# Pool-engine max-splitting and causal-mask code in the attention phase: subtraction from a zero tile in place of scaling, fewer waits, and a small instruction ahead of each mask

A Trainium2 kernel in raw Bass, reviewed for correctness before it was run.

## The reference

~~~python
import numpy as np
import jax
import jax.numpy as jnp
def _softmax(x, axis=-1):
    return jax.nn.softmax(x, axis=axis)
def _gelu(x):
    return jax.nn.gelu(x, approximate=True)
def _silu(x):
    return jax.nn.silu(x)
def _sigmoid(x):
    return jax.nn.sigmoid(x)
def _layernorm(x, axis=-1, eps=1e-05):
    m = jnp.mean(x, axis=axis, keepdims=True)
    v = jnp.var(x, axis=axis, keepdims=True)
    return (x - m) / jnp.sqrt(v + eps)
def _scatter_add(tgt, idx, src, axis=0):
    return tgt.at[idx].add(src)
def _segment_sum(src, seg, n):
    return jax.ops.segment_sum(src, seg, n)
kernel_name = 'mk_macaron_d1_jaxref_r8_68ff08'
def setup_inputs(seed: int=0):
    np.random.seed(seed)
    _w = jnp.asarray
    def _L0_attn_setup():
        import jax, jax.numpy as jnp
        import numpy as np
        D_MODEL = 128
        N_HEADS = 16
        D_K = D_MODEL // N_HEADS
        THETA = 10000.0
        def _rope(x, pos):
            half = D_K // 2
            inv_freq = THETA ** (-jnp.arange(0, half, dtype=jnp.float32) * 2.0 / D_K)
            ang = pos[:, None].astype(jnp.float32) * inv_freq[None, :]
            cos, sin = (jnp.cos(ang), jnp.sin(ang))
            x1, x2 = (x[..., 0::2], x[..., 1::2])
            r1 = x1 * cos - x2 * sin
            r2 = x1 * sin + x2 * cos
            out = jnp.stack([r1, r2], axis=-1).reshape(x.shape)
            return out
        key = jax.random.key(seed)
        ks = jax.random.split(key, 5)
        b, s = (4, 256)
        sc = 1.0 / np.sqrt(D_MODEL)
        return {'x': jax.random.normal(ks[0], (b, s, D_MODEL), dtype=jnp.float32), 'Wq': jax.random.normal(ks[1], (D_MODEL, D_MODEL), dtype=jnp.float32) * sc, 'Wk': jax.random.normal(ks[2], (D_MODEL, D_MODEL), dtype=jnp.float32) * sc, 'Wv': jax.random.normal(ks[3], (D_MODEL, D_MODEL), dtype=jnp.float32) * sc, 'Wo': jax.random.normal(ks[4], (D_MODEL, D_MODEL), dtype=jnp.float32) * sc}
    _L0_attn_in = _L0_attn_setup()
    def _L0_ffn_setup():
        import jax, jax.numpy as jnp
        import numpy as np
        B, S, D, F, E = (4, 256, 128, 512, 8)
        LN_EPS = 1e-05
        key = jax.random.key(seed)
        ks = jax.random.split(key, 6)
        sc = 0.02
        return {'x': jax.random.normal(ks[0], (B, S, D), dtype=jnp.float32), 'Wr': jax.random.normal(ks[1], (D, E), dtype=jnp.float32) * sc, 'br': jnp.zeros((E,), jnp.float32), 'ln_g': jnp.ones((D,), jnp.float32), 'ln_b': jnp.zeros((D,), jnp.float32), 'W1': jax.random.normal(ks[2], (E, D, F), dtype=jnp.float32) * sc, 'b1': jnp.zeros((E, F), jnp.float32), 'W2': jax.random.normal(ks[3], (E, F, D), dtype=jnp.float32) * sc, 'b2': jnp.zeros((E, D), jnp.float32)}
    _L0_ffn_in = _L0_ffn_setup()
    _d = {'L0_attn_x': _L0_attn_in['x'], 'L0_attn_Wq': _L0_attn_in['Wq'], 'L0_attn_Wk': _L0_attn_in['Wk'], 'L0_attn_Wv': _L0_attn_in['Wv'], 'L0_attn_Wo': _L0_attn_in['Wo'], 'L0_ffn_Wr': _L0_ffn_in['Wr'], 'L0_ffn_br': _L0_ffn_in['br'], 'L0_ffn_ln_g': _L0_ffn_in['ln_g'], 'L0_ffn_ln_b': _L0_ffn_in['ln_b'], 'L0_ffn_W1': _L0_ffn_in['W1'], 'L0_ffn_b1': _L0_ffn_in['b1'], 'L0_ffn_W2': _L0_ffn_in['W2'], 'L0_ffn_b2': _L0_ffn_in['b2']}
    _x0 = _d['L0_attn_x']
    _d['L0_attn_x'] = jax.random.normal(jax.random.fold_in(jax.random.key(seed), 1), (4, 1024, 128), dtype=_x0.dtype)
    del _x0
    return _d
def reference(L0_attn_x, L0_attn_Wq, L0_attn_Wk, L0_attn_Wv, L0_attn_Wo, L0_ffn_Wr, L0_ffn_br, L0_ffn_ln_g, L0_ffn_ln_b, L0_ffn_W1, L0_ffn_b1, L0_ffn_W2, L0_ffn_b2):
    def _L0_attn_ref(x, Wq, Wk, Wv, Wo):
        import jax, jax.numpy as jnp
        import numpy as np
        D_MODEL = 128
        N_HEADS = 16
        D_K = D_MODEL // N_HEADS
        THETA = 10000.0
        def _rope(x, pos):
            half = D_K // 2
            inv_freq = THETA ** (-jnp.arange(0, half, dtype=jnp.float32) * 2.0 / D_K)
            ang = pos[:, None].astype(jnp.float32) * inv_freq[None, :]
            cos, sin = (jnp.cos(ang), jnp.sin(ang))
            x1, x2 = (x[..., 0::2], x[..., 1::2])
            r1 = x1 * cos - x2 * sin
            r2 = x1 * sin + x2 * cos
            out = jnp.stack([r1, r2], axis=-1).reshape(x.shape)
            return out
        b, s, _ = x.shape
        pos = jnp.arange(s)
        def split_heads(t):
            return t.reshape(b, s, N_HEADS, D_K).transpose(0, 2, 1, 3).reshape(b * N_HEADS, s, D_K)
        q = split_heads(x @ Wq.T)
        k = split_heads(x @ Wk.T)
        v = split_heads(x @ Wv.T)
        q = _rope(q, pos)
        k = _rope(k, pos)
        score = jnp.einsum('bqd,bkd->bqk', q, k)
        causal = jnp.tril(jnp.ones((s, s), dtype=bool))
        score = jnp.where(causal[None], score, -jnp.inf)
        attn = jax.nn.softmax(score / jnp.sqrt(jnp.float32(D_K)), axis=-1)
        out = jnp.einsum('bqk,bkd->bqd', attn, v)
        out = out.reshape(b, N_HEADS, s, D_K).transpose(0, 2, 1, 3).reshape(b, s, D_MODEL)
        return out @ Wo.T
    def _L0_ffn_ref(x, Wr, br, ln_g, ln_b, W1, b1, W2, b2):
        import jax, jax.numpy as jnp
        import numpy as np
        B, S, D, F, E = (4, 256, 128, 512, 8)
        LN_EPS = 1e-05
        tokens_shape = x.shape[:-1]
        xt = x.reshape(-1, x.shape[-1])
        router_logits = xt @ Wr + br
        router_probs = jax.nn.softmax(router_logits, axis=-1)
        gates = jnp.max(router_probs, axis=-1, keepdims=True)
        idx = jnp.argmax(router_probs, axis=-1)
        onehot = jax.nn.one_hot(idx, E, dtype=xt.dtype)
        mu = jnp.mean(xt, axis=-1, keepdims=True)
        var = jnp.mean(jnp.square(xt - mu), axis=-1, keepdims=True)
        xn = (xt - mu) * jax.lax.rsqrt(var + LN_EPS) * ln_g + ln_b
        h = jnp.einsum('te,td,edf->tf', onehot, xn, W1) + b1[idx]
        h = jax.nn.relu(h)
        y = jnp.einsum('te,tf,efd->td', onehot, h, W2) + b2[idx]
        y = y * gates
        return y.reshape(tokens_shape + (y.shape[-1],))
    x = L0_attn_x
    x = x + 0.5 * _L0_ffn_ref(_layernorm(x, axis=-1), L0_ffn_Wr, L0_ffn_br, L0_ffn_ln_g, L0_ffn_ln_b, L0_ffn_W1, L0_ffn_b1, L0_ffn_W2, L0_ffn_b2)
    x = x + _L0_attn_ref(_layernorm(x, axis=-1), L0_attn_Wq, L0_attn_Wk, L0_attn_Wv, L0_attn_Wo)
    x = x + 0.5 * _L0_ffn_ref(_layernorm(x, axis=-1), L0_ffn_Wr, L0_ffn_br, L0_ffn_ln_g, L0_ffn_ln_b, L0_ffn_W1, L0_ffn_b1, L0_ffn_W2, L0_ffn_b2)
    return x
_drawn_inputs = setup_inputs
def setup_inputs(seed=0):
    import zlib
    import numpy as np
    out = dict(_drawn_inputs(seed))
    spreads = {'L0_ffn_br': (0.0, 0.381),
     'L0_ffn_ln_g': (1.0, 0.6),
     'L0_ffn_ln_b': (0.0, 0.8),
     'L0_ffn_b1': (0.0, 0.8),
     'L0_ffn_b2': (0.0, 0.452)}
    factors = {'L0_ffn_Wr': 2.753, 'L0_ffn_W1': 4.869, 'L0_ffn_W2': 3.81}
    for name, (base, spread) in spreads.items():
        noise = np.random.default_rng([zlib.crc32(name.encode()), seed]).standard_normal(out[name].shape)
        drawn = base * np.exp(spread * noise) if base else spread * noise
        out[name] = jnp.asarray(drawn.astype(out[name].dtype))
    for name, factor in factors.items():
        out[name] = (out[name] * factor).astype(out[name].dtype)
    return out
~~~

## The kernel before

This version passed the check below.

Parts that the change does not touch are left out, as marked.

~~~python
from contextlib import ExitStack, contextmanager
import numpy as np
import concourse.bass as bass
from concourse import mybir
F32 = mybir.dt.float32
BF16 = mybir.dt.bfloat16
U32 = mybir.dt.uint32
I32 = mybir.dt.int32
ALU = mybir.AluOpType
ACT = mybir.ActivationFunctionType
AX = mybir.AxisListType
B, S, D = 4, 1024, 128
H, DK = 16, 8
E, F = 8, 512
P = 128
NT = B * S // P
TB = S // P
FB = F // P
NS = NT + E
EPS = 1e-5
SCALE = DK ** -0.5
NEG = -1e30
QH = 4
NST = B * H // QH
RW = QH * DK
KINDS = 3
PR = KINDS * KINDS * DK
MR = KINDS
CH = 512
NCH = S // CH
CB = CH // P
RING = 3
CONST = {}
# ... lines 34 to 38 left out
CONST_W = _at
# ... lines 40 to 75 left out
def build(nc, x, WqT, WqsT, WkT, WksT, WvT, WoT, Wr, br, ln_g, ln_b, W1, b1, W2, b2, const, out, debug=None):
    ctx = ExitStack()
    with ctx:
        def sb(name, shape, dt=F32):
            return ctx.enter_context(nc.sbuf_tensor(name, shape, dt))
# ... lines 81 to 101 left out
        q_dram = nc.dram_tensor("q_split", (NST, KINDS * DK, NCH, QH, CH), BF16, kind="Internal").ap()
        k_dram = nc.dram_tensor("k_split", (NST, KINDS * DK, QH, S), BF16, kind="Internal").ap()
        sort_dram = [nc.dram_tensor(f"sorted{r}", (NS * P, D), F32, kind="Internal").ap() for r in range(2)]
        ysort_dram = [nc.dram_tensor(f"ysorted{r}", (NS * P, D), F32, kind="Internal").ap() for r in range(2)]
# ... lines 106 to 119 left out
def setup(nc, names):
    n = Names(names)
    with ExitStack() as ctx:
        zero = ctx.enter_context(nc.sbuf_tensor("zero", [P, 4 * D], F32))
        loaded = ctx.enter_context(nc.semaphore("setup_loaded"))
        const_loaded = ctx.enter_context(nc.semaphore("setup_const_loaded"))
        zeroed = ctx.enter_context(nc.semaphore("setup_zeroed"))
        cleared = ctx.enter_context(nc.semaphore("setup_cleared"))
# ... lines 128 to 151 left out
        def _(pool):
            nc.gpsimd.memset(zero[:, :], 0.0).then_inc(zeroed, 1)
            pool.wait_ge(zeroed, 1)
            for r in range(2):
                for k in range(NS // 4):
                    pool.dma_start(n.sort_dram[r][k * 4 * P:(k + 1) * 4 * P, :].rearrange("(p a) d -> p (a d)", a=4),
                                   zero[:, :]).then_inc(cleared, 16)
            pool.wait_ge(cleared, 16 * 2 * (NS // 4))
        @block.vector
# ... lines 161 to 166 left out
def store(nc, tok, out):
    with ExitStack() as ctx:
        stored = ctx.enter_context(nc.semaphore("stored"))
# ... lines 170 to 189 left out
def rsqrt(nc, dve, link, out, var, shifted, root, corr, square_ready, root_ready, turn):
    nc.vector.tensor_scalar(shifted[:, :], var, EPS, None, ALU.add).then_inc(square_ready, 1)
    dve.wait_ge(root_ready, turn)
    link(nc.vector.reciprocal(out[:, :], root[:, :]))
    link(nc.vector.tensor_tensor(corr[:, :], out[:, :], out[:, :], ALU.mult))
    link(nc.vector.tensor_tensor(corr[:, :], corr[:, :], shifted[:, :], ALU.mult))
    link(nc.vector.tensor_scalar(corr[:, :], corr[:, :], -0.5, 1.5, ALU.mult, ALU.add))
    link(nc.vector.tensor_tensor(out[:, :], out[:, :], corr[:, :], ALU.mult))
def root_of(nc, act, root, shifted, square_ready, root_ready, turn):
    act.wait_ge(square_ready, turn)
    nc.scalar.activation(root[:, :], shifted[:, :], ACT.Sqrt).then_inc(root_ready, 1)
def ffn(nc, names, r):
    n = Names(names)
    NCHK = NT // 4
    outer = ExitStack()
    with outer:
        def sb(name, shape, dt=F32):
            return outer.enter_context(nc.sbuf_tensor(f"f{r}_{name}", shape, dt))
# ... lines 208 to 219 left out
        with ExitStack() as ctx:
            def sem(name):
                return ctx.enter_context(nc.semaphore(f"f{r}_{name}"))
            psT = [ctx.enter_context(nc.psum_tensor(f"f{r}_psT{i}", [P, 512], F32)) for i in range(2)]
            psL = ctx.enter_context(nc.psum_tensor(f"f{r}_psL", [P, NT, E], F32))
            psR = ctx.enter_context(nc.psum_tensor(f"f{r}_psR", [P, NT, E], F32))
            psC = ctx.enter_context(nc.psum_tensor(f"f{r}_psC", [P, E], F32))
# ... lines 227 to 235 left out
            def _(dve):
# ... lines 237 to 239 left out
                rsqrt(nc, dve, link, n.rstd, n.mv[:, :, 1], shift, root, corr, square_ready, root_ready, 1)
                link(nc.vector.tensor_tensor(scale[:, :], n.rstd[:, :], n.rstd[:, :], ALU.mult))
                link(nc.vector.tensor_tensor(scale[:, :], scale[:, :], n.mv[:, :, 1], ALU.mult))
                rsqrt(nc, dve, link, rstd_u, scale[:, :], shift, root, corr, square_ready, root_ready, 2)
                link(nc.vector.tensor_tensor(inv_u[:, :], shift[:, :], rstd_u[:, :], ALU.mult))
                link(nc.vector.tensor_tensor(scale[:, :], n.rstd[:, :], rstd_u[:, :], ALU.mult))
                with steps(dve, 0, NT, 4) as t:
                    for k in range(4):
                        nc.vector.tensor_scalar(n.shared[:, ds(t + k, 1), :], n.tok[:, ds(t + k, 1), :],
                                                n.mv[:, ds(t + k, 1), 0], scale[:, ds(t + k, 1)],
                                                ALU.subtract, ALU.mult).then_inc(normed, 1)
                logit, other, rank = lg
                dve.wait_ge(logits_done, NT)
                link(nc.vector.tensor_tensor(logit[:, :, :], psL[:, :, :],
                                             inv_u[:, :].unsqueeze(2).to_broadcast([P, NT, E]), ALU.mult))
                link(nc.vector.tensor_tensor(logit[:, :, :], logit[:, :, :],
                                             n.brb[:, :].unsqueeze(1).to_broadcast([P, NT, E]), ALU.add))
                top, pick = small[4], small[5]
                link(nc.vector.reduce_max(top[:, :], logit[:, :, :], AX.X))
                topb = top[:, :].unsqueeze(2).to_broadcast([P, NT, E])
                link(nc.vector.tensor_tensor(other[:, :, :], logit[:, :, :], topb, ALU.is_equal))
                rampb = n.c("ramp").unsqueeze(1).to_broadcast([P, NT, E])
                link(nc.vector.tensor_tensor(other[:, :, :], other[:, :, :], rampb, ALU.mult))
                link(nc.vector.reduce_max(pick[:, :], other[:, :, :], AX.X))
                nc.vector.tensor_tensor(onehot[:, :, :], pick[:, :].unsqueeze(2).to_broadcast([P, NT, E]),
                                        rampb, ALU.is_equal).then_inc(onehot_ready, 1)
                nc.vector.tensor_tensor(logit[:, :, :], logit[:, :, :], topb, ALU.subtract).then_inc(shifted, 1)
                dve.wait_ge(ranks_done, 2)
                link(nc.vector.tensor_copy(cnt[:, :], psC[:, :]))
# ... lines 269 to 273 left out
                link(nc.vector.tensor_tensor(tri, n.c("tri").rearrange("p (a b) -> p a b", a=E),
                                             ntile[:, :].unsqueeze(1).to_broadcast([P, E, E]), ALU.mult))
                link(nc.vector.reduce_sum(first[:, :], tri, AX.X))
                link(nc.vector.scalar_tensor_tensor(rank[:, :, :],
                                                    first[:, :].unsqueeze(1).to_broadcast([P, NT, E]), float(P),
                                                    psR[:, :, :], ALU.mult, ALU.add))
                link(nc.vector.tensor_tensor(rank[:, :, :], rank[:, :, :], onehot[:, :, :], ALU.mult))
                link(nc.vector.reduce_sum(pick[:, :], rank[:, :, :], AX.X))
                nc.vector.tensor_copy(pos[:, :], pick[:, :]).then_inc(pos_ready, 1)
                link(nc.vector.tensor_tensor(first[:, :], first[:, :], ntile[:, :], ALU.add))
                link(nc.vector.tensor_tensor(te[0][:, :, :], first[0:1, :].unsqueeze(1).to_broadcast([1, NS, E]),
                                             n.c("tile", 1).unsqueeze(2).to_broadcast([1, NS, E]), ALU.is_le))
                link(nc.vector.reduce_sum(tef[:, :], te[0][:, :, :], AX.X))
                link(nc.vector.tensor_scalar(tef[:, :], tef[:, :], float(E - 1), None, ALU.min))
                link(nc.vector.tensor_copy(tile_expert[:, :], tef[:, :]))
                dve.wait_ge(exp_done, 1)
                link(nc.vector.reduce_sum(top[:, :], logit[:, :, :], AX.X))
                link(nc.vector.reciprocal(top[:, :], top[:, :]))
                link(nc.vector.tensor_scalar(half_gate[:, :], top[:, :], 0.5, None, ALU.mult))
            @block.tensor
            def _(pe):
# ... lines 295 to 320 left out
            def _(act):
# ... lines 322 to 329 left out
                nc.scalar.activation(lg[0][:, :, :], lg[0][:, :, :], ACT.Exp).then_inc(exp_done, 1)
            @block.gpsimd
            def _(pool):
                pool.wait_ge(pos_ready, 1)
                pool.wait_ge(normed, NT)
                for t in range(NT):
                    pool.indirect_dma_start(
                        out=n.sort_dram[r][:, :],
                        out_offset=bass.IndirectOffsetOnAxis(ap=pos[:, t:t + 1], axis=0),
                        in_=n.shared[:, t, :], in_offset=None).then_inc(scattered, 16)
                pool.wait_ge(scattered, 16 * NT)
        with ExitStack() as ctx:
            def sem(name):
                return ctx.enter_context(nc.semaphore(f"g{r}_{name}"))
            def psum(name, width=512):
                return ctx.enter_context(nc.psum_tensor(f"g{r}_{name}", [P, width], F32))
            xs = [ctx.enter_context(nc.sbuf_tensor(f"g{r}_xs{i}", [P, D], F32)) for i in range(4)]
            xsT = [ctx.enter_context(nc.sbuf_tensor(f"g{r}_xsT{i}", [P, P], F32)) for i in range(2)]
            hid = [ctx.enter_context(nc.sbuf_tensor(f"g{r}_hid{i}", [P, F], F32)) for i in range(2)]
            hidT = [ctx.enter_context(nc.sbuf_tensor(f"g{r}_hidT{i}", [P, F], F32)) for i in range(2)]
            ys = [ctx.enter_context(nc.sbuf_tensor(f"g{r}_ys{i}", [P, D], F32)) for i in range(4)]
# ... lines 351 to 444 left out
            def _(dve):
                def h_bias(t, k):
# ... lines 447 to 449 left out
                    nc.vector.tensor_tensor(hid[k % 2][:, :], psH[k % 2][:, :], n.b1b[:, ds(e * F, F)],
                                            ALU.add).then_inc(h_ready, 1)
                def y_bias(t, k):
                    e = dve.value_load(tile_expert[0:1, ds(t, 1)], min_val=0, max_val=E - 1)
# ... lines 454 to 456 left out
                    nc.vector.tensor_tensor(ys[k][:, :], psY[k % 2][:, :], n.b2b[:, ds(e * D, D)],
                                            ALU.add).then_inc(y_ready, 1)
                for t in range(6):
                    h_bias(t, t % 4)
# ... lines 461 to 470 left out
                for t in range(NT):
                    dve.wait_ge(gathered, 16 * NT if t == 0 else 0) if t == 0 else None
                    nc.vector.scalar_tensor_tensor(n.tok[:, t, :], n.shared[:, t, :], half_gate[:, t:t + 1],
                                                   n.tok[:, t, :], ALU.mult, ALU.add)
            @block.gpsimd
            def _(pool):
                def keep(t, k):
# ... lines 478 to 484 left out
                for t in range(NT):
                    pool.indirect_dma_start(
                        out=n.shared[:, t, :], out_offset=None, in_=n.ysort_dram[r][:, :],
                        in_offset=bass.IndirectOffsetOnAxis(ap=pos[:, t:t + 1], axis=0)).then_inc(gathered, 16)
                pool.wait_ge(gathered, 16 * NT)
def project(nc, names):
    n = Names(names)
    NC8 = B * NCH
    QB = H // QH
    with ExitStack() as ctx:
        def sb(name, shape, dt=F32):
            return ctx.enter_context(nc.sbuf_tensor(f"p_{name}", shape, dt))
        def psum(name):
            return ctx.enter_context(nc.psum_tensor(f"p_{name}", [P, CH], F32))
        def sem(name):
            return ctx.enter_context(nc.semaphore(f"p_{name}"))
        small = [sb(f"small{i}", [P, NT]) for i in range(3)]
        an = [sb(f"an{i}", [P, CB, D]) for i in range(2)]
        anT = [sb(f"anT{i}", [P, CH]) for i in range(2)]
        rot = [sb(f"rot{i}", [P, CH]) for i in range(2)]
# ... lines 505 to 517 left out
        def _(dve):
# ... lines 519 to 521 left out
            def normalise(g, k):
                wait(dve, turned, g - 1)
                for j in range(CB):
                    last = nc.vector.tensor_scalar(an[k][:, j, :], n.tok[:, ds(g * CB + j, 1), :],
                                                   n.mv[:, ds(g * CB + j, 1), 0], n.rstd[:, ds(g * CB + j, 1)],
                                                   ALU.subtract, ALU.mult)
                last.then_inc(normed, 1)
            def rotate(g, k):
                for i in range(2):
                    dve.wait_ge(proj_done[i], g + 1)
                    wait(dve, rest_done[i], g)
                    nc.vector.tensor_tensor(rot[i][:, :], psP[i][0][:, :], n.c("cos")[:, k * CH:(k + 1) * CH],
                                            ALU.mult)
                    nc.vector.tensor_tensor(tmp[i][:, :], psP[i][1][:, :], n.c("sin")[:, k * CH:(k + 1) * CH],
                                            ALU.mult).then_inc(rotated[i], 1)
            normalise(0, 0)
            normalise(1, 1)
# ... lines 539 to 550 left out
        def _(pe):
            def turn(g, k):
                pe.wait_ge(normed, g + 1)
                wait(pe, turned_copied, g)
                for j in range(CB):
                    last = nc.tensor.transpose(psA[:, j * P:(j + 1) * P], an[k][:, j, :], n.c("ident"))
                last.then_inc(turned, 1)
            def products(g, k):
# ... lines 559 to 565 left out
                wait(pe, v_copied, g)
                for j in range(CB):
                    last = nc.tensor.matmul(psV[:, j * P:(j + 1) * P], anT[k][:, j * P:(j + 1) * P],
                                            n.wproj[:, 4, :], start=True, stop=True)
# ... lines 570 to 584 left out
        def _(act):
# ... lines 586 to 590 left out
            def split(g, k):
                act.wait_ge(v_done, g + 1)
                nc.scalar.activation(n.vals[:, ds((g - k) * 2, QB), k * CB:(k + 1) * CB, :],
                                     psV[:, :].rearrange("p (j q r) -> p q j r", j=CB, q=QB),
                                     ACT.Copy).then_inc(v_copied, 1)
                for i in range(2):
# ... lines 597 to 614 left out
            split(NC8 - 1, 1)
        @block.gpsimd
        def _(pool):
            with steps(pool, 0, NC8, 1) as g:
                for i in range(2):
                    pool.wait_ge(rotated[i], g + 1)
                    nc.gpsimd.tensor_tensor(rot[i][:, :], rot[i][:, :], tmp[i][:, :], ALU.add).then_inc(summed[i], 1)
                for i in range(2):
                    pool.wait_ge(hi_done[i], g + 1)
                    nc.gpsimd.tensor_tensor(rest[i][:, :], rot[i][:, :], part[i][0][:, :],
                                            ALU.subtract).then_inc(rest_done[i], 1)
                for i in range(2):
                    pool.wait_ge(mid_done[i], g + 1)
                    nc.gpsimd.tensor_tensor(part[i][2][:, :], rest[i][:, :], part[i][1][:, :],
                                            ALU.subtract).then_inc(lo_done[i], 1)
        @block.sync
        def _(sp):
# ... lines 632 to 644 left out
def attention(nc, names):
    n = Names(names)
    units = []
    for ch in range(NCH):
        for j in range((ch + 1) * CB):
            q0 = max(j * P, ch * CH)
            units.append((ch, j, q0, (ch + 1) * CH - q0))
    UN = len(units)
    SC = UN * QH
    diagonal = [u for u, (ch, j, q0, w) in enumerate(units) if j * P == q0]
    half_start = [0, CB]
    half_end = [CB, UN]
    tiles = [((h, h + 1), i) for i in range(CB) for h in range(0, QH, 2)]
    HALF_TILES = len(tiles)
    tiles += [((h,), i) for i in range(CB, TB) for h in range(QH)]
    MT = len(tiles)
    def uses(first, last):
        found = []
        for u in range(UN):
            if not last:
                found += [(u, "tile", t) for t in range(u * MT // UN, (u + 1) * MT // UN)]
            if u == 1:
                found.append((u, "turn_max", 1))
            if u == 3 and not first:
                found.append((u, "turn_out", 1))
            if u == 5 and not last:
                found.append((u, "turn_max", 0))
            if u == 7:
                found.append((u, "turn_out", 0))
        return found
    before_loop = [(0, "tile", t) for t in range(MT // 2)] + [(0, "turn_max", 0)]
    before_loop += [(0, "tile", t) for t in range(MT // 2, MT)]
    USES = len(uses(False, False))
    def base(s, first):
        return len(before_loop) if first else len(before_loop) + len(uses(True, False)) + (s - 1) * USES
    PARITY = base(1, False) % 2
    assert USES % 2 == 0
    def q_col(h, q):
        return (q // CH * QH + h) * CH + q % CH
    with ExitStack() as ctx:
        def sb(name, shape, dt=F32):
            return ctx.enter_context(nc.sbuf_tensor(f"a_{name}", shape, dt))
        def psum(name, width):
            return ctx.enter_context(nc.psum_tensor(f"a_{name}", [P, width], F32))
        def sem(name):
            return ctx.enter_context(nc.semaphore(f"a_{name}"))
        qs = [sb(f"qs{i}", [PR + MR, QH * S], BF16) for i in range(RING)]
        ks = [sb(f"ks{i}", [PR + MR, QH * S], BF16) for i in range(RING)]
        vs = [sb(f"vs{i}", [P, TB, QH, 32]) for i in range(RING)]
        MP = KINDS * QH * CB
        prob = sb("prob", [P, RING, QH, CH])
        rowmax = sb("rowmax", [P, QH, TB])
        maxparts = sb("maxparts", [P, P], BF16)
        maxrest = [sb(f"maxrest{i}", [P, QH, CB]) for i in range(2)]
        maxT = [sb(f"maxT{i}", [MP, P], BF16) for i in range(2)]
        outT = sb("outT", [P, CH])
        recip = [sb(f"recip{i}", [P, CB, QH]) for i in range(NCH)]
        psST = [psum(f"psST{i}", CH) for i in range(3)]
        psS = [psum(f"psS{i}", 2 * CH) for i in range(2)]
        psO = psum("psO", CH)
        maxpart = maxparts[:, 0:MP].rearrange("p (k h i) -> p k h i", k=KINDS, h=QH)
        QB = H // QH
        (ring_init, v_ready, scored, use_done, use_read, exp_done, masked, pv_done, out_copied, split_done,
         maxT_ready, split_chain, out_read) = (sem(k) for k in (
             "ring_init", "v_ready", "scored", "use_done", "use_read", "exp_done", "masked", "pv_done",
             "out_copied", "split_done", "maxT_ready", "split_chain", "out_read"))
        stack_loaded = [sem(f"stack_loaded{i}") for i in range(RING)]
        max_loaded = [sem(f"max_loaded{i}") for i in range(2)]
        STACK_DMAS = 1 + KINDS
        block = ctx.enter_context(nc.Block())
        def run(eng, stage):
            stage(0, 0, 0, True, False)
            with eng.Fori(0, (NST - 4) // RING) as i:
                for k in range(1, RING + 1):
                    stage(i * RING + k, k % RING, i + k // RING, False, False)
            for s in range(NST - RING, NST):
                stage(s, s % RING, s // RING, False, s == NST - 1)
        @block.sync
        def _(sp):
            def load(s, r):
                wait(sp, scored, (s - RING + 1) * SC)
                sp.dma_start(ks[r][0:PR, :], n.k_dram[ds(s, 1), :, :, :].rearrange("s d h t -> (s d) (h t)")
                             .unsqueeze(0).to_broadcast([KINDS, KINDS * DK, QH * S])).then_inc(stack_loaded[r], 16)
                for kind in range(KINDS):
                    sp.dma_start(qs[r][kind * KINDS * DK:(kind + 1) * KINDS * DK, :],
                                 n.q_dram[ds(s, 1), kind * DK:(kind + 1) * DK, :, :, :]
                                 .rearrange("s d c h t -> (s d) (c h t)").unsqueeze(0)
                                 .to_broadcast([KINDS, DK, QH * S])).then_inc(stack_loaded[r], 16)
            def load_max(s, r, half):
                sp.wait_ge(maxT_ready, 2 * s + half + 1)
                sp.dma_start(qs[r][PR:PR + MR, half * QH * CH:(half + 1) * QH * CH],
                             maxT[half][:, :]).then_inc(max_loaded[half], 16)
            def stage(s, r, turn, first, last):
                if not first and not last and not (isinstance(s, int) and s + 2 >= NST):
                    load(s + 2, (r + 2) % RING)
                load_max(s, r, 1)
                if not last:
                    load_max(s + 1, (r + 1) % RING, 0)
            sp.wait_ge(ring_init, RING)
            load(0, 0)
            load(1, 1)
# ... lines 746 to 749 left out
        def _(pe):
# ... lines 751 to 767 left out
            def turn_max(s, half, index, ps):
                use(index)
                pe.wait_ge(split_done, 2 * s + half + 1)
                nc.tensor.transpose(ps[:, 0:P // 2].bitcast(BF16), maxparts[:, :], n.identb[:, :]).then_inc(use_done, 1)
            def turn_out(s, ch, index, ps):
                use(index)
                pe.wait_ge(out_copied, 2 * s + ch + 1)
                for b in range(CB):
                    last = nc.tensor.transpose(ps[:, b * P:(b + 1) * P], outT[:, b * P:(b + 1) * P], n.c("ident"))
                last.then_inc(use_done, 1)
# ... lines 778 to 786 left out
            def weigh(s, r, u):
# ... lines 788 to 795 left out
                for h in range(QH):
                    last = nc.tensor.matmul(psO[32 * h:32 * h + 32, c0:c0 + w], vs[r][:, j, h, :],
                                            prob[:, u % RING, h, 0:w], start=(j == 0),
                                            stop=(u + 1 in half_end))
                last.then_inc(pv_done, 1)
            def stage(s, r, turn, first, last):
                b, parity = base(s, first), base(0, True) % 2 if first else PARITY
                todo = list(enumerate(uses(first, last)))
                for u in range(UN):
                    if u >= 2:
                        weigh(s, r, u - 2)
                    elif not first:
                        weigh(s - 1, (r - 1) % RING, UN - 2 + u)
                    scores(s, r, u)
                    for k, (at, what, arg) in todo:
# ... lines 811 to 813 left out
                        if what == "tile":
                            tile((r + 1) % RING, turn + (r + 1) // RING, arg, b + k, ps)
                        elif what == "turn_max":
                            turn_max(s if arg else s + 1, arg, b + k, ps)
                        else:
                            turn_out(s - 1 if arg else s, arg, b + k, ps)
            for k, (_, what, arg) in enumerate(before_loop):
                if what == "tile":
                    tile(0, 0, arg, k, psS[k % 2])
                else:
                    turn_max(0, arg, k, psS[k % 2])
            run(pe, stage)
            weigh(NST - 1, (NST - 1) % RING, UN - 2)
            weigh(NST - 1, (NST - 1) % RING, UN - 1)
            end = base(NST - 1, False) + len(uses(False, True))
            turn_out(NST - 1, 1, end, psS[end % 2])
        @block.scalar
        def _(act):
            def exps(s, u):
                ch, j, q0, w = units[u]
                wait(act, pv_done, s * UN + u - 2)
                for h in range(QH):
                    act.wait_ge(scored, s * SC + u * QH + h + 1)
                    nc.scalar.activation(prob[:, u % RING, h, 0:w], psST[(u * QH + h) % 3][:, 0:w], ACT.Exp,
                                         scale=SCALE).then_inc(exp_done, 1)
            def copy_out(s, ch):
                act.wait_ge(pv_done, s * UN + half_end[ch])
                wait(act, out_read, 2 * s + ch)
                nc.scalar.activation(outT[:, :], psO[:, :], ACT.Copy).then_inc(out_copied, 1)
            def stage(s, r, turn, first, last):
                for u in range(UN):
                    if u == 1 and not first:
                        copy_out(s - 1, 1)
                    if u == half_end[0] + 1:
                        copy_out(s, 0)
                    exps(s, u)
            run(act, stage)
            copy_out(NST - 1, 1)
        @block.vector
        def _(dve):
            nc.vector.memset(maxparts[:, :], 0.0)
            for r in range(RING):
                nc.vector.memset(ks[r][64:PR + MR, :], 1.0)
                nc.vector.memset(vs[r][:, :, :, DK + 1:], 0.0)
                nc.vector.memset(vs[r][:, :, :, DK:DK + 1], 1.0).then_inc(ring_init, 1)
            def reduce(s, t, index, ps):
                heads, i = tiles[t]
                if t in (0, HALF_TILES):
                    wait(dve, split_done, 2 * s - 1 + (t > 0))
                dve.wait_ge(use_done, index + 1)
                width = (i + 1) * P
                if len(heads) == 2:
                    src = ps[:, :].rearrange("p (a c) -> p a c", a=2)[:, :, 0:width]
                    nc.vector.reduce_max(rowmax[:, heads[0]:heads[0] + 2, i], src, AX.X).then_inc(use_read, 1)
                else:
                    nc.vector.reduce_max(rowmax[:, heads[0]:heads[0] + 1, i], ps[:, 0:width],
                                         AX.X).then_inc(use_read, 1)
            def copy_max(s, half, index, ps):
                dve.wait_ge(use_done, index + 1)
                wait(dve, max_loaded[half], s * 16)
                nc.vector.tensor_copy(maxT[half][:, :],
                                      ps[0:MP, 0:P // 2].bitcast(BF16)).then_inc(use_read, 1)
                dve.wait_ge(use_read, index + 1)
                dve.sem_inc(maxT_ready, 1)
            def normalise(s, ch, index, ps):
                dve.wait_ge(use_done, index + 1)
                src = ps[:, 0:CH].rearrange("p (b h c) -> p b h c", b=CB, h=QH)
                nc.vector.reciprocal(recip[ch][:, :, :], src[:, :, :, DK]).then_inc(out_read, 1)
                dve.wait_ge(out_read, 2 * s + ch + 1)
                nc.vector.tensor_tensor(
                    n.shared[:, ds((s // QB) * TB + ch * CB, CB), ds((s % QB) * RW, RW)]
                    .rearrange("p j (h d) -> p j h d", h=QH),
                    src[:, :, :, 0:DK], recip[ch][:, :, :].unsqueeze(3).to_broadcast([P, CB, QH, DK]),
                    ALU.mult).then_inc(use_read, 1)
            def do(s, what, arg, index, ps):
                if what == "tile":
                    reduce(s + 1, arg, index, ps)
                elif what == "turn_max":
                    copy_max(s if arg else s + 1, arg, index, ps)
                else:
                    normalise(s - 1 if arg else s, arg, index, ps)
            def stage(s, r, turn, first, last):
                b, parity = base(s, first), base(0, True) % 2 if first else PARITY
                for k, (_, what, arg) in enumerate(uses(first, last)):
                    do(s, what, arg, b + k, psS[(parity + k) % 2])
            for k, (_, what, arg) in enumerate(before_loop):
                do(-1, what, arg, k, psS[k % 2])
            run(dve, stage)
            end = base(NST - 1, False) + len(uses(False, True))
            normalise(NST - 1, 1, end, psS[end % 2])
        @block.gpsimd
        def _(pool):
            half_ready = {}
            for what, found in (("first", uses(True, False)), ("middle", uses(False, False))):
                for half, t in ((0, HALF_TILES - 1), (1, MT - 1)):
                    half_ready[what, half] = [k for k, (_, w, a) in enumerate(found) if (w, a) == ("tile", t)][0] + 1
            turns = [0, None]
            def split(s, half, count, order):
                pool.wait_ge(ring_init, RING)
                pool.wait_ge(use_read, count)
                wait(pool, maxT_ready, 2 * s + half)
                src = rowmax[:, :, half * CB:(half + 1) * CB]
                done = order * 4
                def link(ins, k):
                    ins.then_inc(split_chain, 1)
                    pool.wait_ge(ring_init, RING)
                    pool.wait_ge(split_chain, done + k)
                link(nc.gpsimd.tensor_scalar(maxpart[:, 0, :, :], src, -1.0, None, ALU.mult), 1)
                link(nc.gpsimd.tensor_tensor(maxrest[0][:, :, :], src, maxpart[:, 0, :, :], ALU.add), 2)
                link(nc.gpsimd.tensor_scalar(maxpart[:, 1, :, :], maxrest[0][:, :, :], -1.0, None, ALU.mult), 3)
                link(nc.gpsimd.tensor_tensor(maxrest[1][:, :, :], maxrest[0][:, :, :], maxpart[:, 1, :, :],
                                             ALU.add), 4)
                nc.gpsimd.tensor_scalar(maxpart[:, 2, :, :], maxrest[1][:, :, :], -1.0, None,
                                        ALU.mult).then_inc(split_done, 1)
            def values(s, r):
                wait(pool, pv_done, (s - RING + 1) * UN)
                nc.gpsimd.tensor_copy(vs[r][:, :, :, 0:DK],
                                      n.vals[:, ds(s, 1), :, :].rearrange("p s j (h d) -> p (s j) h d", h=QH)
                                      ).then_inc(v_ready, 1)
            def mask(s, u):
                pool.wait_ge(ring_init, RING)
                pool.wait_ge(exp_done, s * SC + (u + 1) * QH)
                part = prob[:, u % RING, :, 0:P]
                nc.gpsimd.affine_select(out=part, in_=part, compare_op=ALU.is_ge, fill=0.0, base=0,
                                        pattern=[[0, QH], [1, P]], channel_multiplier=-1).then_inc(masked, 1)
            def stage(s, r, turn, first, last):
                for u in diagonal:
                    if u == half_end[0] + CB:
                        if not last:
                            split(s + 1, 0, base(s, first) + half_ready["first" if first else "middle", 0],
                                  2 * s + 2)
                            values(s + 1, (r + 1) % RING)
                    mask(s, u)
                if not last:
                    split(s + 1, 1, base(s, first) + half_ready["first" if first else "middle", 1], 2 * s + 3)
            pool.wait_ge(ring_init, RING)
            values(0, 0)
            split(0, 0, HALF_TILES, 0)
            split(0, 1, len(before_loop), 1)
            run(pool, stage)
def output_projection(nc, names):
    n = Names(names)
    QB = H // QH
    G = NT // CB
    with ExitStack() as ctx:
        oT = [ctx.enter_context(nc.sbuf_tensor(f"o_T{i}", [P, CH], F32)) for i in range(2)]
        psT = [ctx.enter_context(nc.psum_tensor(f"o_psT{i}", [P, CH], F32)) for i in range(2)]
        psY = [ctx.enter_context(nc.psum_tensor(f"o_psY{i}", [P, CH], F32)) for i in range(2)]
        turned, turned_copied, projected, added = (ctx.enter_context(nc.semaphore(f"o_{k}")) for k in (
            "turned", "turned_copied", "projected", "added"))
        block = ctx.enter_context(nc.Block())
        @block.tensor
        def _(pe):
            def product(g):
                pe.wait_ge(turned_copied, g + 1)
                wait(pe, added, g - 1)
                for j in range(CB):
                    last = nc.tensor.matmul(psY[g % 2][:, j * P:(j + 1) * P], oT[g % 2][:, j * P:(j + 1) * P],
                                            n.wproj[:, 5, :], start=True, stop=True)
                last.then_inc(projected, 1)
            for g in range(G):
                wait(pe, turned_copied, g - 1)
                for j in range(CB):
                    last = nc.tensor.transpose(psT[g % 2][:, j * P:(j + 1) * P],
                                               n.shared[:, g * CB + j, :], n.c("ident"))
                last.then_inc(turned, 1)
                if g >= 1:
# ... lines 981 to 989 left out
        def _(dve):
            for g in range(G):
                dve.wait_ge(projected, g + 1)
                part = n.tok[:, g * CB:(g + 1) * CB, :]
                nc.vector.tensor_tensor(part, part, psY[g % 2][:, :].rearrange("p (j d) -> p j d", j=CB),
                                        ALU.add).then_inc(added, 1)
_OUT = (B, S, D)
def kernel(**inputs):
# ... lines 998 to 1013 left out
    args = {k: nc.dram_tensor(f"in_{k}", a.shape, mybir.dt.from_np(a.dtype), kind="ExternalInput").ap()
            for k, a in arrays.items()}
    out = nc.dram_tensor("out_x", _OUT, F32, kind="ExternalOutput").ap()
# ... lines 1017 to 1020 left out
~~~

## The change

The change thins out the synchronisation on the Pool queue during attention. The repeated waits on `ring_init` inside `split`, `link` and `mask` are dropped, because one wait at the head of the Pool program already covers the initialisation. The negations in the three-way bf16 split of the row maxima become `tensor_tensor` subtractions from a constant zero tile, so that every step of the split uses one instruction form. In `mask`, a one-element add into `gate` takes up the wait on `exp_done`, and the `affine_select` follows it in the queue.

~~~diff
--- before.py
+++ after.py
@@ -696,8 +696,10 @@
         rowmax = sb("rowmax", [P, QH, TB])
         maxparts = sb("maxparts", [P, P], BF16)
         maxrest = [sb(f"maxrest{i}", [P, QH, CB]) for i in range(2)]
         maxT = [sb(f"maxT{i}", [MP, P], BF16) for i in range(2)]
+        zeros = sb("zeros", [P, QH, CB])
+        gate = sb("gate", [1, 1])
         outT = sb("outT", [P, CH])
         recip = [sb(f"recip{i}", [P, CB, QH]) for i in range(NCH)]
         psST = [psum(f"psST{i}", CH) for i in range(3)]
         psS = [psum(f"psS{i}", 2 * CH) for i in range(2)]
@@ -851,8 +853,9 @@
             copy_out(NST - 1, 1)
         @block.vector
         def _(dve):
             nc.vector.memset(maxparts[:, :], 0.0)
+            nc.vector.memset(zeros[:, :, :], 0.0)
             for r in range(RING):
                 nc.vector.memset(ks[r][64:PR + MR, :], 1.0)
                 nc.vector.memset(vs[r][:, :, :, DK + 1:], 0.0)
                 nc.vector.memset(vs[r][:, :, :, DK:DK + 1], 1.0).then_inc(ring_init, 1)
@@ -906,35 +909,33 @@
             half_ready = {}
             for what, found in (("first", uses(True, False)), ("middle", uses(False, False))):
                 for half, t in ((0, HALF_TILES - 1), (1, MT - 1)):
                     half_ready[what, half] = [k for k, (_, w, a) in enumerate(found) if (w, a) == ("tile", t)][0] + 1
-            turns = [0, None]
             def split(s, half, count, order):
-                pool.wait_ge(ring_init, RING)
                 pool.wait_ge(use_read, count)
                 wait(pool, maxT_ready, 2 * s + half)
                 src = rowmax[:, :, half * CB:(half + 1) * CB]
                 done = order * 4
                 def link(ins, k):
                     ins.then_inc(split_chain, 1)
-                    pool.wait_ge(ring_init, RING)
                     pool.wait_ge(split_chain, done + k)
-                link(nc.gpsimd.tensor_scalar(maxpart[:, 0, :, :], src, -1.0, None, ALU.mult), 1)
+                zero = zeros[:, :, :]
+                link(nc.gpsimd.tensor_tensor(maxpart[:, 0, :, :], zero, src, ALU.subtract), 1)
                 link(nc.gpsimd.tensor_tensor(maxrest[0][:, :, :], src, maxpart[:, 0, :, :], ALU.add), 2)
-                link(nc.gpsimd.tensor_scalar(maxpart[:, 1, :, :], maxrest[0][:, :, :], -1.0, None, ALU.mult), 3)
+                link(nc.gpsimd.tensor_tensor(maxpart[:, 1, :, :], zero, maxrest[0][:, :, :], ALU.subtract), 3)
                 link(nc.gpsimd.tensor_tensor(maxrest[1][:, :, :], maxrest[0][:, :, :], maxpart[:, 1, :, :],
                                              ALU.add), 4)
-                nc.gpsimd.tensor_scalar(maxpart[:, 2, :, :], maxrest[1][:, :, :], -1.0, None,
-                                        ALU.mult).then_inc(split_done, 1)
+                nc.gpsimd.tensor_tensor(maxpart[:, 2, :, :], zero, maxrest[1][:, :, :],
+                                        ALU.subtract).then_inc(split_done, 1)
             def values(s, r):
                 wait(pool, pv_done, (s - RING + 1) * UN)
                 nc.gpsimd.tensor_copy(vs[r][:, :, :, 0:DK],
                                       n.vals[:, ds(s, 1), :, :].rearrange("p s j (h d) -> p (s j) h d", h=QH)
                                       ).then_inc(v_ready, 1)
             def mask(s, u):
-                pool.wait_ge(ring_init, RING)
                 pool.wait_ge(exp_done, s * SC + (u + 1) * QH)
                 part = prob[:, u % RING, :, 0:P]
+                nc.gpsimd.tensor_tensor(gate[:, :], zeros[0:1, 0, 0:1], zeros[0:1, 0, 1:2], ALU.add)
                 nc.gpsimd.affine_select(out=part, in_=part, compare_op=ALU.is_ge, fill=0.0, base=0,
                                         pattern=[[0, QH], [1, P]], channel_multiplier=-1).then_inc(masked, 1)
             def stage(s, r, turn, first, last):
                 for u in diagonal:
~~~

## The check

The check is the build for the chip, then a run in the instruction-level simulator with its race detector on. The run must end, and the outputs must be finite and agree with the reference within bounds. The ways it can end:

A. it passes
B. a data race: two accesses to the same memory (SBUF, PSUM or DRAM) that nothing orders, a PSUM bank conflict among them
C. a semaphore race: a wait that different increments can meet, or an increment or clear that is not ordered with a wait and can change what the wait sees
D. deadlock or hang: instructions wait on each other for ever, whether the build finds the cycle, the simulator stops, or the run times out
E. NaN or inf turns up in an output or on the way
F. wrong values: finite, but they differ from the reference by more than the check allows
G. a read of memory that was never written or still holds another tile's data, or an access out of bounds
H. the build refuses the kernel: no space, an operand or instruction that the hardware rules do not allow, or a check of the builder such as low-precision accumulation
I. the chip stops the program with an error

## The review, before the run

**Initialisation of `zeros`.** DVE writes it with `nc.vector.memset(zeros[:, :, :], 0.0)`, which has no increment. It stands before the three `ring_init` increments on the same in-order engine. Pool still executes `pool.wait_ge(ring_init, RING)` before `values(0, 0)`, the two first splits and `run(pool, stage)`. The older `maxparts` memset is published in the same way, and that version passed. No read of unwritten bytes.

**Removed waits.** `ring_init` reaches 3 once and is never cleared or raised again. After the head wait, every later wait for 3 is already met. Removing them loses no edge.

**`split` chain.** Four `split_chain` increments per split and `done = order * 4` are unchanged. The orders are 0, 1, then `2*s+2` and `2*s+3`, so consecutive splits own consecutive groups of four. Each read after write inside the chain still has its wait. Step five increments `split_done`. The next split waits for `maxT_ready >= 2*s + half`, which comes after the PE transpose that waited for `split_done`. Reuse of `maxparts` and `maxrest[1]` is therefore ordered. `rowmax` keeps its `use_read` and `split_done` handshakes.

**Numerics.** `tensor_tensor(out, zero, src, ALU.subtract)` gives 0 − src, rounded to bf16 exactly as −1·src was, apart from the sign of a zero. The residuals `src + maxpart` are unchanged. All operands have shape [P, QH, CB] = [128, 4, 4]. `project` already runs a Pool `tensor_tensor` subtract into `part[i][2]`, so the operation is not new to this engine.

**Waits before `tensor_tensor`.** Waits with loop-dependent values now stand directly ahead of Pool `tensor_tensor` instructions. `project` does the same with `pool.wait_ge(rotated[i], g + 1)`, so the build should accept it.

**`mask`.** Pool waits for `exp_done`, runs the `gate` add, then runs `affine_select`. The wait precedes both in one queue, so the select on `prob` is still behind the exponentials. `masked` still rises once per diagonal unit, on the select. Slot reuse holds: units 0 and 3 share a slot, and `exps(s, 3)` waits for the `pv_done` of unit 0.

**`gate`, the place that deserves the least trust.** It is one 4-byte cell, written for units 0–3 and 8–11 in each of 16 stages, 128 writes in all. It has no increment and no reader. The writes of units 0 and 1 have no semaphore between them: `exps(s, 1)` waits for `pv_done >= s*UN - 1`, which says nothing about `masked` of unit 0. Only Pool program order separates them.

The case is write after write by one engine at one address in partition 0. The Trainium skill's GPSIMD Engine Reference warns about an instruction that reads partitions which a different core wrote. Here core 0 makes every write and nothing reads the cell. The PE accumulates into `psO` across units in program order, with no wait of its own on `pv_done` in the lines shown, and that passed. PE accumulation may be a special case, so a strict detector could still report `gate`.

**Space.** `zeros` takes 64 bytes per partition and `gate` takes 4. The attention tensors come to about 89 KB. The persistent tensors, estimated with both expert weights resident, bring the total near 206,000 bytes against about 213,000 usable. It is fairly full, but the addition is tiny.

**End of block.** The last `gate` write precedes an `affine_select` whose increment the PE needs. Other blocks already end with instructions that carry no increment.

**PSUM, deadlock.** No PSUM access changes, and no wait is added or raised. Pool gains 128 tiny instructions.

Chances: A 0.68, B 0.19, C 0.02, D 0.02, E 0.01, F 0.02, G 0.01, H 0.04, I 0.01.

Forecast: A

## The result

The version failed with a data race.

~~~text
RaceCondition: Single-core race (core 0)
WRITE(a_gate) without proper synchronization with prior op WRITE(a_gate) which is Pool instruction #197, but this WRITE is only synchronized with Pool instructions through #195.
Prior Instruction I-7981 :  PL TensorTensor wait:S[a_exp_done]>=4 out=[dt.float32@a_gate_set:[[1, 1], [1, 1]]] in=[dt.float32@a_zeros_set:[[16, 1], [1, 1]], dt.float32@a_zeros_set+1:[[16, 1], [1, 1]]] op=AluOpType.add 
Current Instruction I-7984 :  PL TensorTensor wait:S[a_exp_done]>=8 out=[dt.float32@a_gate_set:[[1, 1], [1, 1]]] in=[dt.float32@a_zeros_set:[[16, 1], [1, 1]], dt.float32@a_zeros_set+1:[[16, 1], [1, 1]]] op=AluOpType.add 
~~~

## The repair

A later version passed the same check. Against the failing version:

~~~diff
--- before.py
+++ after.py
@@ -692,19 +692,19 @@
         ks = [sb(f"ks{i}", [PR + MR, QH * S], BF16) for i in range(RING)]
         vs = [sb(f"vs{i}", [P, TB, QH, 32]) for i in range(RING)]
         MP = KINDS * QH * CB
         prob = sb("prob", [P, RING, QH, CH])
         rowmax = sb("rowmax", [P, QH, TB])
         maxparts = sb("maxparts", [P, P], BF16)
         maxrest = [sb(f"maxrest{i}", [P, QH, CB]) for i in range(2)]
         maxT = [sb(f"maxT{i}", [MP, P], BF16) for i in range(2)]
         zeros = sb("zeros", [P, QH, CB])
-        gate = sb("gate", [1, 1])
+        gate = sb("gate", [1, UN])
         outT = sb("outT", [P, CH])
         recip = [sb(f"recip{i}", [P, CB, QH]) for i in range(NCH)]
         psST = [psum(f"psST{i}", CH) for i in range(3)]
         psS = [psum(f"psS{i}", 2 * CH) for i in range(2)]
         psO = psum("psO", CH)
         maxpart = maxparts[:, 0:MP].rearrange("p (k h i) -> p k h i", k=KINDS, h=QH)
         QB = H // QH
         (ring_init, v_ready, scored, use_done, use_read, exp_done, masked, pv_done, out_copied, split_done,
          maxT_ready, split_chain, out_read) = (sem(k) for k in (
@@ -928,19 +928,19 @@
                                         ALU.subtract).then_inc(split_done, 1)
             def values(s, r):
                 wait(pool, pv_done, (s - RING + 1) * UN)
                 nc.gpsimd.tensor_copy(vs[r][:, :, :, 0:DK],
                                       n.vals[:, ds(s, 1), :, :].rearrange("p s j (h d) -> p (s j) h d", h=QH)
                                       ).then_inc(v_ready, 1)
             def mask(s, u):
                 pool.wait_ge(exp_done, s * SC + (u + 1) * QH)
                 part = prob[:, u % RING, :, 0:P]
-                nc.gpsimd.tensor_tensor(gate[:, :], zeros[0:1, 0, 0:1], zeros[0:1, 0, 1:2], ALU.add)
+                nc.gpsimd.tensor_tensor(gate[:, u:u + 1], zeros[0:1, 0, 0:1], zeros[0:1, 0, 1:2], ALU.add)
                 nc.gpsimd.affine_select(out=part, in_=part, compare_op=ALU.is_ge, fill=0.0, base=0,
                                         pattern=[[0, QH], [1, P]], channel_multiplier=-1).then_inc(masked, 1)
             def stage(s, r, turn, first, last):
                 for u in diagonal:
                     if u == half_end[0] + CB:
                         if not last:
                             split(s + 1, 0, base(s, first) + half_ready["first" if first else "middle", 0],
                                   2 * s + 2)
                             values(s + 1, (r + 1) % RING)
~~~

## Which parts matter

Each of these was run through the same check:

- only the part of the repair at lines 701 to 701 (from `gate = sb("gate", [1, 1])`) of the failing version: was refused by the build ("AssertionError: tensor_tensor free size mismatch: AP[0] has 12 elements per partition, AP[1] has 1 elements per partition /   line 954, in _: run(pool, stage) /   line 718, in run: stage(0, 0, 0, True, False)")
- only the part of the repair at lines 937 to 937 (from `nc.gpsimd.tensor_tensor(gate[:, :], zeros[0:1, 0, 0:1], zeros[0:1, 0, `) of the failing version: was refused by the build ("IndexError: slice (Some(1), Some(2), None) for dimension 1 is out of range [0, 1] for [1, 1] /   line 954, in _: run(pool, stage) /   line 718, in run: stage(0, 0, 0, True, False)")

## Why

**The fault.** `gate = sb("gate", [1, 1])` is one 4-byte cell. Every call of `mask` writes it with `nc.gpsimd.tensor_tensor(gate[:, :], zeros[0:1, 0, 0:1], zeros[0:1, 0, 1:2], ALU.add)`. The instruction raises no semaphore, and nothing reads the cell.

**Which two writes.** The wait in `mask` is `s * SC + (u + 1) * QH`, with QH = 4. For s = 0 it gives 4 at u = 0 and 8 at u = 1. The message shows `wait:S[a_exp_done]>=4` on the prior write and `>=8` on the current one. They are `mask(0, 0)` and `mask(0, 1)`, the first two masks of the first stage.

**Why nothing orders them.** The second write waits only for eight increments of `exp_done`. On ACT, `exps(0, 1)` calls `wait(act, pv_done, s * UN + u - 2)`, which is -1, so it asks nothing of the PE's use of unit 0. Its other waits are on `scored`, for products ahead of which the first stage calls no `weigh`. No path leads back to the Pool write of unit 0. The increment of `masked` on the following `affine_select` could carry that ordering, but nothing before the second write depends on it. Only the Pool queue's own order separates the two writes, and the detector does not accept that.

**The number 195.** In the first stage, `mask(0, 0)` directly follows `split(0, 1, len(before_loop), 1)`. The last Pool wait on Pool's own work there is `split_chain` after the fourth step. The fifth step raises only `split_done`, which PE awaits in `turn_max`, listed for u = 1 after that unit's `scores`. If each Pool operation counts as one, the fourth step is #195, the fifth #196 and the gate write #197. That fits the message; the numbering rule itself is not shown.

**The repair.** `gate = sb("gate", [1, UN])` with `gate[:, u:u + 1]` gives each unit its own cell, with UN = 12. A cell is then written at most once per stage. Before the next write to cell u, `exps(s + 1, u)` waits for `pv_done` at (s + 1)·12 + u - 2 = 12s + u + 10. `weigh(s, r, u)` supplies count 12s + u + 1, so it lies behind that wait. The wait on `masked` in `weigh` must be among the lines left out. The `affine_select` that raises `masked` follows the gate write on Pool. The repeated writes thus gain a semaphore path, if the increment of `masked` is taken to cover the Pool write just ahead of its `affine_select`, and the detector accepted this.

**Which parts matter.** Neither line stands alone. With only the wider tile, `gate[:, :]` has 12 elements against 1 in the inputs, and the build refuses the size mismatch. With only the new index, the slice from 1 to 2 is outside `[1, 1]`, and the build raises IndexError. The two lines are one edit.

The repair leaves the removed `ring_init` waits, the subtractions and the memset of `zeros` as they were, and that version passed. They do not cause the failure by themselves. No stored value that anyone uses changes, so as far as results go the repair satisfies the checker.

**Not settled.** The message reports the first pair only; later pairs such as units 1 and 2 have the same shape. Dropping the gate instruction would remove the write, and indexing it by `u % RING` looks sufficient by the same `pv_done` count. Neither was run.

## On a chip

Most likely only the checker objects: both writes store 0.0 + 0.0 in the same cell, and no line shown reads it. The Trainium skill's GPSIMD Engine Reference says consecutive Pool instructions do not hold the eight cores to one another, but that each core works on its own 16 partitions, and this cell lies in partition 0, so one core makes every write. No run on a chip is shown.

## The review in hindsight

The review found the exact pair and the exact reason: "The writes of units 0 and 1 have no semaphore between them", with the `pv_done` count of `s*UN - 1`. It named `gate` as the place of least trust and gave B 0.19. It then chose A.

The step that went wrong was to lean on "Here core 0 makes every write and nothing reads the cell." That is true of the code, but it argues that the bytes cannot go wrong on the chip. The question was whether the detector counts Pool queue order between two writes as ordering, and this was taken as likely on one doubtful precedent.

The precedent offered, PE accumulation into `psO`, is another engine and another kind of write, and the review itself allowed that it "may be a special case". The review cites no passing Pool code that writes one cell twice with only queue order between.

The code pointed the other way. In `split`, the Pool program waits on its own `split_chain` after each of the first four steps, although all run on one queue. Program order on Pool is not relied on there for a read after a write, and the new gate write had no such wait.

The findings on `ring_init`, `split`, `zeros` and the numerics agree with the repaired version, which kept those lines and passed.

## What to carry to other kernels

A scratch or dummy output still counts as a write for the race detector, even when nobody reads it and the value is always the same. When a change adds such an instruction to a loop, find the semaphore path from each write of the cell to the next; if only the engine's queue order separates them, expect a report on Pool. If each use is given its own cell, check whether a wait already in the kernel covers the distance to that cell's next use: count that distance, and change the tile's shape and the index together.
